# A change to a kernel

A Trainium2 kernel in raw Bass. Each change is traced through the code before it is run; then its result is given, and at the end why.

## The inputs

The reference program's inputs, by name, type and shape:

~~~text
L0_attn_x: float32 [1, 4096, 256]
L0_attn_ln_gamma: float32 [256]
L0_attn_ln_beta: float32 [256]
L0_attn_W_up: float32 [256, 256]
L0_attn_b_up: float32 [256]
L0_attn_conv_w: float32 [128, 1, 3]
L0_attn_conv_b: float32 [128]
L0_attn_W_delta: float32 [128, 128]
L0_attn_b_delta: float32 [128]
L0_attn_W_B: float32 [128, 64]
L0_attn_W_C: float32 [128, 64]
L0_attn_A_log: float32 [128, 64]
L0_attn_D: float32 [128]
L0_attn_W_down: float32 [128, 256]
L0_attn_b_down: float32 [256]
L0_ffn_gate: float32 [256, 8]
L0_ffn_experts_w1: float32 [8, 256, 1024]
L0_ffn_experts_w2: float32 [8, 1024, 256]
L0_ffn_experts_w3: float32 [8, 256, 1024]
~~~

## The kernel

This version passes the check below. Parts that the changes do not touch are left out, as marked.

~~~python
from contextlib import ExitStack
import numpy as np
import concourse.bass as bass
from concourse import mybir
P = 128
T, D, E, I, N = 4096, 256, 8, 1024, 64
NT = T // P
CH = 512
NC = T // CH
TC = CH // P
PAIRS = P // 2
QUADS = PAIRS // 4
PAIR_COUNT = NC * PAIRS
SLOT = P
FULL = 2 * T // SLOT
TILES = FULL + E - 1
KS = I // P
STEPS = KS // 2
SW = 2 * SLOT
WROW = 2 * 2 * P + D
BLOCKS = 2 * NT
BATCH = 4
BATCHES = BLOCKS // BATCH
TR = 4
H_RING, P_RING, B_RING, D_RING = 8, 8, 2, 4
EARLY_SETS, SETS = 3, 7
YH_RING = 6
# ... lines 28 to 37 stand in the diff
                  right=("pairs", 20),
                  exp=("delta", 2), ln=("delta", 3),
                  less=("delta", 4), sum=("delta", 5), round=("delta", 10), low=("delta", 11), store=("delta", 13),
                  stack=("delta", 17))
WORK_PARTS = dict(sum=4, conv=3, add=2, tanh=2, sigmoid=2)
BIAS_AT = 61
TURNING = 22
AGAIN_AT = (NC - 1) * PAIRS + 10
def turns_by_pair():
# ... lines 47 to 53 stand in the diff
        for j in range(STEPS):
            by_pair[first + STEP_PAIR[form][j]].append(("step", i, j))
            by_pair[first + OUT_PAIR[form][j]].append(("out", i, j))
    def next_free(s):
        return next(p for p in range(s, PAIR_COUNT) if sum(LOAD_OF[kind] for kind, i, j in by_pair[p]) <= 2)
    for c in range(NC):
        if c > 0:
            at = PAIRS * c + 6
            for h in range(2):
                at = next_free(at)
                by_pair[at].append(("down", c - 1, h))
        if c + 1 < NC:
# ... lines 66 to 73 left out
PAIR_OF = {t: s for s, here in enumerate(BY_PAIR) for t in here}
RESULTS_AT = min(PAIR_OF[("out", TILES - 1, STEPS - 1)] + 8, PAIR_COUNT - 1)
TURNS = [t for here in BY_PAIR for t in here if t[0] != "out"]
NUMBER = {t: i for i, t in enumerate(TURNS)}
def work_by_pair():
    work = [[] for _ in range(PAIR_COUNT)]
    for c in range(1, NC):
        for name, (kind, after) in WORK_AFTER.items():
            for r in range(WORK_PARTS.get(name, 1)):
                first = PAIRS * (c - 1) if kind == "pairs" else PAIR_OF[(kind, c, 0)]
                work[first + after + r].append((name, c, r))
    return work
WORK = work_by_pair()
def mamba_and_experts(nc, x, gam, bet, w_up, b_up, conv_w, conv_b, w_dl, b_dl, w_b2, w_c2, a_log,
                      dvec, w_dn, b_dn, gate, w_all, c_ident, c_upper, c_pick, c_win, c_first,
                      c_start, c_token, out):
    with ExitStack() as ctx:
        def sb(name, shape, dt=F32):
            return ctx.enter_context(nc.sbuf_tensor(name, shape, dt))
        def sem(name):
            return ctx.enter_context(nc.semaphore(name))
# ... lines 95 to 98 left out
        xn = sb("xn", [P, NT, D])
# ... lines 100 to 133 left out
        quarter = sb("quarter", [P, 4])
        rs2 = sb("rs2", [P, NT])
        route = sb("route", [P, 8, NT])
        row_i = sb("row_i", [P, TILES], I32)
        new_i = sb("new_i", [P, TILES], I32)
        live_i = sb("live_i", [P, TILES], I32)
        wup = hid[:, 0:2, :]
        upper, cpick = hid[:, 2, 0:P], hid[:, 2, P:P + 32]
        ones, first, start, token = (hid[:, 3, a:b] for a, b in ((0, P), (P, P + E), (P + E, P + E + TILES),
                                                                 (P + E + TILES, P + E + TILES + NT)))
        gsb = hid[:, 3, 2 * P - 2 * E:2 * P].rearrange("p (h e) -> p h e", h=2)
        w_in = ue[:, :, 0:P]
# ... lines 146 to 151 stand in the diff
        h_ring, p_ring = ring[:, 0:H_RING, :], ring[:, H_RING:H_RING + P_RING, :]
        b_ring = ring[:, H_RING + P_RING:H_RING + P_RING + B_RING, :]
        dl_ring = ring[:, H_RING + P_RING + B_RING:H_RING + P_RING + B_RING + D_RING, :]
        stat = ring[:, 14, 0:6 * NT].rearrange("p (n k) -> p n k", k=6)
        mv = ring[:, 14, 192:192 + 2 * NT].rearrange("p (n k) -> p n k", k=2)
        rs, ve, root, ve2, root2 = (ring[:, 14, 256 + NT * k:256 + NT * (k + 1)] for k in range(5))
        def small(k, n=NT * E):
            return ring[:, 16 + k // 2, (k % 2) * 256:(k % 2) * 256 + n]
        def columns(b):
            return (xg, o_sb)[b % 2][:, :, :].rearrange("p s c -> p (s c)").rearrange("p (n c) -> p n c", c=P)
        def hots(b):
            home = ring[:, 8 + 2 * (b % 2):10 + 2 * (b % 2), :].rearrange("p a t -> p (a t)")
# ... lines 164 to 188 left out
        banks = [ctx.enter_context(nc.psum_tensor(f"bank{i}", [P, 512], F32)) for i in range(8)]
        a_bank, du_bank, y_bank = banks[0:2], banks[2:4], banks[4]
        gu_bank, o_bank = banks[5:7], banks[7]
        def last_bank(c, h):
            return banks[2 * (c % 2) + h]
        def bank_of(turn):
            return gu_bank[NUMBER[turn] % 2]
        def product_bank(c, kind):
            return bank_of((kind, c, 0)) if c else banks[7]
        def half_banks(c):
            return banks[2:4] if c % 2 == 0 else gu_bank
        s_x = [sem(f"s_x{i}") for i in range(4)]
        s_first, s_cst, s_ones, s_mask, s_pick, s_xst = (sem(k) for k in ("s_first", "s_cst", "s_ones", "s_mask", "s_pick", "s_xst"))
        s_setup, s_aneg, s_norm1, s_yh, s_stat, s_root = (sem(k) for k in ("s_setup", "s_aneg", "s_norm1", "s_yh", "s_stat", "s_root"))
        s_xtr, s_xev, s_ytr, s_yev = (sem(k) for k in ("s_xtr", "s_xev", "s_ytr", "s_yev"))
        s_lr, s_lrev, s_logit, s_lcopy, s_lback = (sem(k) for k in ("s_lr", "s_lrev", "s_logit", "s_lcopy", "s_lback"))
        s_rt, s_rex, s_rex2, s_cnt, s_slot, s_table = (sem(k) for k in ("s_rt", "s_rex", "s_rex2", "s_cnt", "s_slot", "s_table"))
        s_equal, s_val, s_hot, s_perm, s_placed = (sem(k) for k in ("s_equal", "s_val", "s_hot", "s_perm", "s_placed"))
        s_gatew, s_tapset = sem("s_gatew"), sem("s_tapset")
        s_cv, s_cvs, s_taps, s_first_sum, s_tanh, s_sig, s_u, s_sr = (sem(k) for k in ("s_cv", "s_cvs", "s_taps", "s_first_sum", "s_tanh", "s_sig", "s_u", "s_sr"))
        s_dp, s_bc, s_bcev, s_sp, s_dlt, s_hi = (sem(k) for k in ("s_dp", "s_bc", "s_bcev", "s_sp", "s_dlt", "s_hi"))
# ... lines 210 to 212 left out
        s_sel, s_exp, s_bm, s_scan = (sem(k) for k in ("s_sel", "s_exp", "s_bm", "s_scan"))
# ... lines 214 to 232 left out
        def _(sp):
            sp.dma_start(ident[:, :], c_ident).then_inc(s_first, 16)
            sp.dma_start(gsb[:, :, :], gate.rearrange("(h p) e -> p h e", p=P)).then_inc(s_first, 16)
            sp.dma_start(token[:, :], c_token).then_inc(s_first, 16)
            sp.dma_start(cpick, c_pick).then_inc(s_first, 16)
            for q in range(4):
                sp.dma_start(xn[:, 8 * q:8 * q + 8, :],
                             x[0, 1024 * q:1024 * q + 1024, :].rearrange("(n p) c -> p n c", p=P)).then_inc(s_x[q], 16)
            for dst, src in ((upper, c_upper), (win[:, :], c_win.rearrange("(c n) w -> n c w", c=2)),
                             (first[:, :], c_first), (start[:, :], c_start),
# ... lines 243 to 248 left out
                sp.dma_start(dst, src).then_inc(s_cst, 16)
            for q in range(4):
                sp.wait_ge(s_norm1, 2 * q + 2)
                sp.dma_start(xn_d[1024 * q:1024 * q + 1024, :].rearrange("(n p) c -> p n c", p=P),
                             xn[:, 8 * q:8 * q + 8, :]).then_inc(s_xst, 16)
            def store_parts(c):
                sp.wait_ge(s_dlt, (c + 1) * KD)
                sp.dma_start(delta_d[:, cols(c)], stage("dlt")).then_inc(s_partd, 16)
                for n, name in enumerate(("hi", "lo")):
                    sp.dma_start(parts_d[n, :, cols(c)], stage(name)).then_inc(s_partd, 16)
            def load_stack(c):
                sp.wait_ge(s_partd, STORES * (c + 1))
                ge(sp, s_sel, PAIRS * (c - 1))
                for n in range(2):
                    sp.dma_start(stack[64 * n:64 * n + 64, c % 2, :, :].bitcast(F32),
                                 parts_d[n, :, cols(c)].rearrange("(j c) t -> c j t", c=64)).then_inc(s_stack[c % 2], 16)
            rows_at, is_new = {}, {}
            def load_weights(i, steps):
                if i not in rows_at:
                    rows_at[i] = sp.value_load(row_i[0:1, i:i + 1], min_val=0, max_val=(E - 1) * KS)
                    is_new[i] = sp.value_load(new_i[0:1, i:i + 1], min_val=0, max_val=1)
                slots = [2 * j + r for j in steps for r in range(2)]
                with sp.If(is_new[i] > 0):
                    for k in slots:
                        ge(sp, s_o, STEPS * (i - 1) + k // 2 + 1)
                        sp.dma_start(wring[:, k, :], w_all[bass.ds(rows_at[i] + k, 1), :, :].rearrange("a p c -> p (a c)")
                                     ).then_inc(s_w[k], 16)
                with sp.Else():
                    for k in slots:
                        ge(sp, s_o, STEPS * (i - 1) + k // 2 + 1)
                        sp.sem_inc(s_w[k], 16)
            def load_results(c):
                for m in range(2):
                    sp.dma_start(result_rows(c, m),
                                 results[m * T + c * CH:m * T + (c + 1) * CH, :].rearrange("(n p) c -> p n c", p=P)
# ... lines 284 to 289 stand in the diff
                    if name == "store":
# ... lines 291 to 300 stand in the diff
                if s == RESULTS_AT:
                    sp.wait_ge(s_o, STEPS * TILES)
                    sp.wait_ge(s_res, 16 * TILES)
                    for c in range(EARLY_SETS):
                        load_results(c)
                if s == AGAIN_AT:
                    sp.wait_ge(s_bm, (NC - 1) * PAIRS)
                    sp.wait_ge(s_hc, (NC - 1) * PAIRS)
                    sp.wait_ge(s_partd, STORES * NC)
                    sp.wait_ge(s_red, QUADS * (NC - 1) + 1)
                if s >= AGAIN_AT and (s - AGAIN_AT) % 5 == 0 and s < AGAIN_AT + 5 * NC:
                    c = (s - AGAIN_AT) // 5
                    sp.dma_start(x_again[c], x[0, cols(c), :].rearrange("(n p) c -> p n c", p=P)).then_inc(s_again, 16)
            sp.wait_ge(s_gated, NC)
            sp.wait_ge(s_carry, NC * QUADS)
            for c in range(EARLY_SETS, SETS):
                load_results(c)
            for c in range(NC):
                sp.wait_ge(s_fin, 2 * c + 2)
                sp.dma_start(out[0, cols(c), :].rearrange("(n p) c -> p n c", p=P), out_rows(c)).then_inc(s_st[c % 4], 16)
                if c + SETS < NC:
                    load_results(c + SETS)
            for k in range(4):
                sp.wait_ge(s_st[k], 16 * NC // 4)
# ... lines 325 to 335 stand in the diff
                pool.indirect_dma_start(xg[:, i % 2, :], None, xn_d,
                                        bass.IndirectOffsetOnAxis(source[:, i:i + 1], 0)).then_inc(s_xg, 16)
            def state_by_c(s):
                c = s // PAIRS
                if s % PAIRS == 0:
                    pool.wait_ge(s_bcev, 2 * c + 2)
                if s == 0:
                    pool.wait_ge(s_perm, BATCHES)
                pool.wait_ge(s_scan, s + 1)
                ge(pool, s_red, (s - P_RING) // 4 + 1)
                pool.tensor_tensor(p_ring[:, s % P_RING, :], h_ring[:, s % H_RING, :], of_chunk(c_rep, c, 2),
                                   ALU.mult).then_inc(s_hc, 1)
            def bias_rows(c):
                pool.wait_ge(s_xst, 16 * 4)
                rows = xn[:, c * TC:(c + 1) * TC, 0:D]
                pool.tensor_tensor(rows, rows, bdn[:, :].unsqueeze(1).broadcast_to([P, TC, D]), ALU.add).then_inc(s_bias, 1)
            def hidden(i, j):
                k = STEPS * i + j
# ... lines 354 to 361 left out
            def after_outs(here):
                for turn, i, k in here:
                    if turn == "out" and k == STEPS - 1:
                        scatter_results(i)
            def after_turns(here):
                for turn, i, k in here:
                    if turn == "rows" and i + 1 < TILES:
                        gather_rows(i + 1)
# ... lines 370 to 392 left out
                    pool.wait_ge(s_sp, KS_P * c + 6)
                    pool.tensor_tensor(stage("wm"), stage("wm"), stage("ex"), ALU.subtract).then_inc(s_dlt, 1)
                elif part == 2:
                    pool.wait_ge(s_dlt, base + 2)
                    pool.tensor_tensor(stage("dlt"), stage("dlt"), stage("wm"), ALU.subtract).then_inc(s_dlt, 1)
                else:
                    pool.wait_ge(s_dlt, base + 3)
                    pool.wait_ge(s_u, c + 1)
                    pool.tensor_tensor(stage("du"), stage("dlt"), stage("u"), ALU.mult).then_inc(s_dlt, 1)
            def low_part(c):
                pool.wait_ge(s_hi, c + 1)
# ... lines 404 to 425 stand in the diff
                    elif name == "silu":
                        silu_of_left(c)
                    elif name == "right":
                        gate_of_right(c)
                    elif name == "sum":
                        delta_sum(c, r)
                    elif name == "low":
                        low_part(c)
                if s % PAIRS == BIAS_AT:
                    bias_rows(s // PAIRS)
            state_by_c(PAIR_COUNT - 1)
# ... lines 437 to 442 left out
        def _(act):
            def pick_columns(part):
                chosen = cpick.rearrange("p (a c) -> p a c", c=2).unsqueeze(2).broadcast_to([P, QUADS, N, 2])
                return act.activation(pick[:, part * QUADS:(part + 1) * QUADS, :].rearrange("p a (n c) -> p a n c", c=2),
                                      chosen, ACT.Identity, scale=mask[:, part:part + 1])
# ... lines 448 to 450 left out
            def evict_x(c):
                act.wait_ge(s_xtr, c + 1)
                ge(act, s_logit, c - 1)
                for h in range(2):
                    ins = act.activation(colsT[c % 2][:, h, :], banks[2 * (c % 2) + h][:, :], ACT.Copy)
                ins.then_inc(s_xev, 1)
# ... lines 457 to 460 left out
            def make_taps():
                act.wait_ge(s_setup, 1)
                for tap in range(3):
                    act.activation(taps[:, tap, :], ident[:, :], ACT.Identity, scale=half[:, tap:tap + 1])
                act.activation(taps[:, 3, :], ident[:, :], ACT.Identity, scale=vec[:, 11:12]).then_inc(s_tapset, 1)
# ... lines 466 to 470 left out
            for c in range(NC):
                if c in roots:
                    first_root(roots[c])
                if c == 7:
                    act.wait_ge(s_stat, 35)
                    act.activation(root2, ve2, ACT.Sqrt).then_inc(s_root, 1)
                evict_x(c)
                if c:
                    evict_logits(c - 1)
                if c == 5:
                    make_taps()
# ... lines 482 to 488 stand in the diff
                if c < 2:
                    act.wait_ge(s_logit, NC - 1 + c)
                ge(act, s_lr, c - 1)
                for h in range(2):
                    ins = act.activation(colsT[c % 2][:, h, :], banks[h][:, :], ACT.Identity,
                                         bias=vec[:, 2 + h:3 + h], scale=vec[:, h:h + 1])
                ins.then_inc(s_yev, 1)
            def evict_halves(c):
                left, right = half_banks(c)
                act.wait_ge(s_lr, c + 1)
                act.activation(c_rep[:, c, 2:CH + 2], left[:, :], ACT.Identity, bias=vec[:, 4:5])
                if c < NC - 1:
                    act.activation(c_rep[:, c + 1, 0:2], left[:, CH - 2:CH], ACT.Identity, bias=vec[:, 4:5])
                act.activation(b_rep[:, cols(c)], right[:, :], ACT.Identity, bias=half[:, 4:5], scale=0.5).then_inc(s_lrev, 1)
            def evict_conv(c):
                act.wait_ge(s_cv, c + 1)
                act.activation(stage("cv"), product_bank(c, "conv")[:, :], ACT.Identity, bias=half[:, 3:4]).then_inc(s_cvs, 1)
            def tap_product(c, part):
                if part == 0:
                    act.wait_ge(s_partd, STORES * c)
                    act.wait_ge(s_lrev, c + 1)
                tap = 2 - part
                act.activation(stage(("cv", "thl", "thr")[part]), of_chunk(c_rep, c, tap), ACT.Identity,
                               bias=0.0 if part else half[:, 3:4], scale=half[:, tap:tap + 1]).then_inc(s_taps, 1)
# ... lines 513 to 518 left out
            def sigmoids(c, part):
                act.wait_ge(s_tanh, 2 * c + 1 + part)
                name = ("thl", "thr")[part]
                act.activation(stage(name), stage(name), ACT.Identity, bias=1.0).then_inc(s_sig, 1)
            def softplus(c, part):
# ... lines 524 to 527 left out
                elif part == 1:
                    act.wait_ge(s_sp, KS_P * c + 1)
                    act.activation(stage("ex"), stage("ex"), ACT.Exp, scale=-1.0).then_inc(s_sp, 1)
                elif part == 2:
                    act.wait_ge(s_sp, KS_P * c + 3)
                    act.activation(stage("wm"), stage("ex"), ACT.Identity, bias=1.0).then_inc(s_sp, 1)
                    act.activation(stage("ln"), stage("ex"), ACT.Ln, bias=1.0).then_inc(s_sp, 1)
                else:
                    act.wait_ge(s_sp, KS_P * c + 4)
                    act.activation(stage("wm"), stage("wm"), ACT.Identity, bias=-1.0).then_inc(s_sp, 1)
# ... lines 538 to 558 left out
            def tanh_and_up(i, j):
                k, bank = STEPS * i + j, bank_of(("step", i, j))
                act.wait_ge(s_gu, k + 1)
                ge(act, s_gt, k)
                act.activation(th[:, :], bank[:, 0:SW], ACT.Tanh, scale=0.5).then_inc(s_th, 1)
                ge(act, s_hid, k - 1)
                act.activation(ue[:, k % 2, :], bank[:, SW:2 * SW], ACT.Copy).then_inc(s_ue, 1)
            def evict_out(i):
                act.wait_ge(s_o, STEPS * (i + 1))
                if i == 0:
                    act.wait_ge(s_placed, 5)
                ge(act, s_res, 16 * i)
                act.activation(o_sb[:, i % 2, :], o_bank[:, 0:D], ACT.Identity, scale=weight[:, i:i + 1]).then_inc(s_oev, 1)
# ... lines 572 to 587 left out
            def outs(here):
                for turn, i, k in here:
                    if turn == "out" and k == STEPS - 1:
# ... lines 591 to 593 left out
            scale_rows(0)
            evict_logits(NC - 1)
            scale_rows(1)
            evict_columns(0)
            scale_rows(2)
            act.activation(a_neg[:, :], a_neg[:, :], ACT.Exp).then_inc(s_aneg, 1)
            evict_halves(0)
            evict_columns(1)
            evict_conv(0)
            for part in range(2):
                tanhs(0, part)
            for part in range(2):
                sigmoids(0, part)
            act.wait_ge(s_rex, 1)
            act.activation(small(4, NT), small(3, NT), ACT.Exp).then_inc(s_rex2, 1)
            evict_halves(1)
            evict_columns(2)
            scale_rows(3)
            softplus(0, 0)
            softplus(0, 1)
# ... lines 614 to 631 stand in the diff
                load_delta(s)
            for s in range(PAIR_COUNT):
                if s + D_RING - 1 < PAIR_COUNT:
                    load_delta(s + D_RING - 1)
                act.wait_ge(s_dl[s % D_RING], 16 * (s // D_RING + 1))
                ge(act, s_scan, s - 1)
                act.activation(a_bank[s % 2][:, :], dl_ring[:, s % D_RING, :], ACT.Exp,
                               scale=a_neg[:, s % PAIRS:s % PAIRS + 1]).then_inc(s_exp, 1)
                for name, c, r in WORK[s]:
                    if name == "conv":
                        tap_product(c, r)
                    elif name == "tanh":
# ... lines 644 to 646 left out
                    elif name in ("exp", "ln", "less"):
                        softplus(c, 1 + ("exp", "ln", "less").index(name))
# ... lines 649 to 658 left out
            for c in range(NC):
                act.wait_ge(s_f, c + 1)
                ge(act, s_fin, 2 * (c - 1))
                for h in range(2):
                    act.activation(last_bank(c, h)[:, :].rearrange("p (n c) -> p n c", c=D),
                                   half_rows(result_rows(c, 0), h), ACT.Tanh, scale=0.5).then_inc(s_tf, 1)
        @block.vector
        def _(v):
# ... lines 667 to 679 left out
            def stat_step(ins):
                n_st[0] += 1
                ins.then_inc(s_stat, 1)
# ... lines 683 to 689 left out
            for q in range(4):
                own = slice(8 * q, 8 * q + 8)
                v.wait_ge(s_x[q], 16)
                for n in range(8 * q, 8 * q + 8):
                    ins = v.bn_stats(stat[:, n, :], xn[:, n, :])
                stat_step(ins)
                for n in range(8 * q, 8 * q + 8):
                    ins = v.bn_aggr(mv[:, n, :], stat[:, n, :])
                stat_step(ins)
# ... lines 699 to 701 left out
                for n in range(8 * q, 8 * q + 8):
                    ins = v.tensor_scalar(xn[:, n, :], xn[:, n, :], mv[:, n, 0:1], rs[:, n:n + 1], ALU.subtract, ALU.mult)
                    if n % TC == TC - 1:
                        ins.then_inc(s_norm1, 1)
# ... lines 706 to 716 left out
            refine(rs2[:, :], root2, ve2)
            n_rt = [0]
            def link(ins):
                n_rt[0] += 1
                ins.then_inc(s_rt, 1)
# ... lines 722 to 730 left out
            descend = first[:, :].unsqueeze(1).broadcast_to([P, NT, E])
            for m in range(2):
                ins = v.tensor_copy(ne(lg)[:, 16 * m:16 * m + 16, :], gu_bank[m][:, :].rearrange("p (n k) -> p n k", k=32)[:, :, 0:E])
            link(ins)
# ... lines 735 to 770 left out
            link(v.tensor_copy(whole, slot_hi))
            link(v.tensor_scalar(whole, whole, P - 1, None, ALU.bitwise_and))
            link(v.tensor_copy(slot_lo, whole))
            link(v.tensor_tensor(slot_hi, slot_hi, slot_lo, ALU.subtract))
            v.wait_ge(s_rex2, 1)
            link(v.tensor_scalar(den, ratio, 1.0, None, ALU.add))
            link(v.reciprocal(den, den))
            link(v.tensor_scalar(prob[:, 0, :], den, 0.5, None, ALU.mult))
            v.tensor_tensor(prob[:, 1, :], prob[:, 0, :], ratio, ALU.mult)
            for k in range(2):
                ins = v.tensor_scalar(goal[:, k, :], token[:, :], float(k * T + 1), None, ALU.add)
            ins.then_inc(s_slot, 1)
# ... lines 783 to 789 stand in the diff
                                            ALU.is_equal, ALU.mult)
                else:
                    v.tensor_tensor(hots(b)[:, :, 1, :], blocks(slot_hi, b).unsqueeze(2).broadcast_to([P, BATCH, TILES]),
                                    tiles[:, :].unsqueeze(1).broadcast_to([P, BATCH, TILES]), ALU.is_equal).then_inc(s_equal, 1)
                v.tensor_tensor(columns(b), blocks(slot_lo, b).unsqueeze(2).broadcast_to([P, BATCH, P]),
                                iota[:, :].unsqueeze(1).broadcast_to([P, BATCH, P]), ALU.is_equal).then_inc(s_hot, 1)
            def placed():
                goals, weights = y_bank[:, 0:TILES], y_bank[:, TILES:2 * TILES]
                v.wait_ge(s_perm, BATCHES)
                v.tensor_scalar(place[:, :], goals, 0.5, None, ALU.is_lt).then_inc(s_placed, 1)
                v.tensor_copy(weight[:, :], weights)
                v.wait_ge(s_placed, 1)
                v.scalar_tensor_tensor(out=place[:, :], in0=tiles[:, :], scalar=beyond[:, :], in1=place[:, :],
                                       op0=ALU.add, op1=ALU.mult).then_inc(s_placed, 1)
                v.wait_ge(s_placed, 2)
                v.scalar_tensor_tensor(out=place[:, :], in0=goals, scalar=-1.0, in1=place[:, :],
                                       op0=ALU.add, op1=ALU.add).then_inc(s_placed, 1)
                v.wait_ge(s_placed, 3)
                v.tensor_copy(dest[:, :], place[:, :]).then_inc(s_placed, 1)
                v.wait_ge(s_placed, 4)
# ... lines 810 to 816 stand in the diff
            link(v.tensor_tensor(tl, start[:, :].unsqueeze(2).broadcast_to([P, TILES, E]),
                                 ends.unsqueeze(1).broadcast_to([P, TILES, E]), ALU.is_ge))
            link(v.tensor_reduce(te2, tl, AX.X, ALU.add))
            link(v.tensor_scalar(new, te2, float(E), None, ALU.is_lt))
            link(v.tensor_copy(live_i[:, :], new))
            link(v.tensor_scalar(te2, te2, float(E - 1), float(KS), ALU.min, ALU.mult))
            v.memset(new[:, 0:1], 1.0)
# ... lines 824 to 831 stand in the diff
                    v.wait_ge(s_bcev, 2 * c + 1)
                v.wait_ge(s_sel, s + 1)
                ge(v, s_scan, s - B_RING + 1)
                v.tensor_tensor(b_ring[:, s % B_RING, :], du_bank[s % 2][:, :], b_rep[:, cols(c)], ALU.mult).then_inc(s_bm, 1)
            def scan(s):
                q = s % PAIRS
                v.wait_ge(s_exp, s + 1)
                v.wait_ge(s_bm, s + 1)
                ge(v, s_hc, s - H_RING + 1)
                ge(v, s_carry, (s - H_RING) // 4 + 1)
                v.tensor_tensor_scan(out=h_ring[:, s % H_RING, :], data0=a_bank[s % 2][:, :],
                                     data1=b_ring[:, s % B_RING, :], initial=carry[:, q:q + 1],
                                     op0=ALU.mult, op1=ALU.add).then_inc(s_scan, 1)
            def gates(here):
                for turn, i, j in here:
                    if turn == "step":
                        k = STEPS * i + j
# ... lines 849 to 854 left out
                v.wait_ge(s_red, QUADS * (c + 1))
                v.wait_ge(s_sr, c + 1)
                v.tensor_tensor(sr[:, c % 2, :], y_bank[:, :], sr[:, c % 2, :], ALU.mult).then_inc(s_gated, 1)
            def add_rows(c, h):
                v.wait_ge(s_dn, 2 * c + h + 1)
                v.wait_ge(s_bias, c + 1)
                rows = xn[:, c * TC + 2 * h:c * TC + 2 * h + 2, 0:D]
                v.tensor_tensor(rows, rows, bank_of(("down", c, h))[:, :].rearrange("p (n c) -> p n c", c=D), ALU.add
                                ).then_inc(s_add, 1)
            for s in range(PAIR_COUNT):
                mult(s)
# ... lines 866 to 873 stand in the diff
                if s:
                    for turn, t, h in BY_PAIR[s - 1]:
                        if turn == "down":
                            add_rows(t, h)
            scan(PAIR_COUNT - 1)
            gates(BY_PAIR[PAIR_COUNT - 1])
            gate_chunk(NC - 1)
            def mix(c):
                chain = [last_bank(c, h)[:, :].rearrange("p (n c) -> p n c", c=D) for h in range(2)]
                v.wait_ge(s_add, 2 * c + 2)
                ge(v, s_st[c % 4], 16 * (c // 4))
# ... lines 885 to 888 left out
                for h in range(2):
                    v.wait_ge(s_mix, 4 * c + h + 1)
                    v.scalar_tensor_tensor(out=chain[h], in0=chain[h], scalar=0.5,
                                           in1=half_rows(xn[:, c * TC:(c + 1) * TC, :], h),
# ... lines 893 to 903 left out
        def _(pe):
            pe.wait_ge(s_first, 16 * FIRSTS)
            def transpose_chunk(src, n0, pair):
                for h in range(2):
                    for n in range(TC):
                        ins = pe.transpose(pair[h][:, n * P:(n + 1) * P], src[:, n0 + n, h * P:(h + 1) * P], ident[:, :])
                return ins
            def logits(c):
# ... lines 912 to 914 left out
                for h in range(2):
                    for n in range(TC):
                        ins = pe.matmul(bank[32 * n:32 * n + 32, 0:P], wide_gate[:, h, :], colsT[c % 2][:, h, n * P:(n + 1) * P],
                                        start=(h == 0), stop=(h == 1), skip_group_check=True)
                ins.then_inc(s_logit, 1)
# ... lines 920 to 925 left out
            for c in range(NC):
                pe.wait_ge(s_norm1, c + 1)
                ge(pe, s_xev, c - 1)
                transpose_chunk(xn, c * TC, banks[2 * (c % 2):2 * (c % 2) + 2]).then_inc(s_xtr, 1)
                if c > 0:
                    logits(c - 1)
                if c > 1:
                    logits_back(c - 2)
            def transpose_y(c):
                pe.wait_ge(s_yh, c + 1)
                if c == 0:
# ... lines 937 to 944 stand in the diff
                elif c == 1:
                    pe.wait_ge(s_rt, 1)
                ge(pe, s_lrev, c - 1)
                for m, bank in enumerate(half_banks(c)):
# ... lines 949 to 954 stand in the diff
                    pe.wait_ge(s_tapset, 1)
                    pe.wait_ge(s_lcopy, NC)
                    pe.wait_ge(s_lrev, c + 1)
                    for tap in range(3):
                        ins = pe.matmul(product_bank(c, kind)[:, :], taps[:, tap, :], of_chunk(c_rep, c, tap),
                                        start=(tap == 0), stop=(tap == 2))
                    ins.then_inc(s_cv, 1)
                    return
                if kind == "delta":
                    pe.wait_ge(s_u, c + 1)
                elif c == 0 and kind == "b":
                    pe.wait_ge(s_sp, 2)
                elif c == 0:
                    pe.wait_ge(s_bcev, 1)
                w = wdl[:, :] if kind == "delta" else wbc[:, "bc".index(kind), :]
# ... lines 970 to 977 stand in the diff
                                    start=(b == 0 and n == 0), stop=(b == BATCHES - 1 and n == BATCH - 1))
                ins.then_inc(s_perm, 1)
            pe.wait_ge(s_cst, 16 * CONSTS)
            logits(NC - 1)
            logits_back(NC - 2)
            transpose_y(0)
            logits_back(NC - 1)
            left_right(0)
            pe.wait_ge(s_cnt, 1)
            pe.wait_ge(s_ones, 1)
            pe.matmul(y_bank[:, 0:256], upper, small(7), start=True, stop=True)
            pe.matmul(y_bank[:, 256:512], ones[:, :], small(7), start=True, stop=True).then_inc(s_cnt, 1)
            transpose_y(1)
            product(0, "conv")
            left_right(1)
            transpose_y(2)
            pe.wait_ge(s_setup, 1)
# ... lines 995 to 1012 stand in the diff
            def if_live(tile, products, bank, done):
                if tile < FULL:
                    products().then_inc(done, 1)
                    return
                if tile not in live:
                    live[tile] = pe.value_load(live_i[0:1, tile:tile + 1], min_val=0, max_val=1)
                with pe.If(live[tile] > 0):
                    products().then_inc(done, 1)
                with pe.Else():
                    pe.matmul(bank[:, 0:2], ident[:, :], ident[:, 0:2], start=True, stop=True).then_inc(done, 1)
            def reduce_quad(q):
                i = q % QUADS
                pe.wait_ge(s_hc, 4 * q + 4)
                if q == 0:
                    pe.wait_ge(s_placed, 3)
# ... lines 1028 to 1031 left out
                for g in range(4):
                    ins = pe.matmul(y_bank[32 * g:32 * g + 32, :], win[:, 30 - 2 * i:62 - 2 * i],
                                    p_ring[:, (4 * q + g) % P_RING, :], start=False, stop=(i == QUADS - 1),
                                    skip_group_check=True)
                ins.then_inc(s_red, 1)
            def down(c, h):
                pe.wait_ge(s_gated, c + 1)
                for n in range(2):
                    ins = pe.matmul(bank_of(("down", c, h))[:, n * D:(n + 1) * D], sr[:, c % 2, (2 * h + n) * P:(2 * h + n + 1) * P],
                                    wdn[:, :], start=True, stop=True)
                ins.then_inc(s_dn, 1)
            def expert_out(k):
                i, r = k // STEPS, k % STEPS
# ... lines 1045 to 1047 left out
                def products():
                    for m in range(2):
                        ins = pe.matmul(o_bank[:, 0:D], hid[:, k % 4, m * SLOT:(m + 1) * SLOT], wring[:, 2 * r + m, 4 * P:WROW],
                                        start=(r == 0 and m == 0), stop=(r == STEPS - 1 and m == 1), skip_group_check=True)
                    return ins
                if_live(i, products, o_bank, s_o)
            def transpose_rows(i):
                bank = bank_of(("rows", i, 0))
                pe.wait_ge(s_xg, 16 * (i + 1))
                def products():
                    for h in range(2):
                        ins = pe.transpose(bank[:, h * SLOT:(h + 1) * SLOT], xg[:, i % 2, h * P:(h + 1) * P], ident[:, :])
                    return ins
                if_live(i, products, bank, s_tr)
            def gate_and_up(i, j):
# ... lines 1063 to 1066 left out
                    pe.wait_ge(s_w[k], 16 * (i + 1))
                def products():
                    for r in range(2):
                        for m in range(2):
                            for h in range(2):
                                ins = pe.matmul(bank[:, m * SW + r * SLOT:m * SW + (r + 1) * SLOT],
                                                wring[:, 2 * j + r, (2 * m + h) * P:(2 * m + h + 1) * P],
                                                xgT[:, i % 2, h, :], start=(h == 0), stop=(h == 1))
                    return ins
                if_live(i, products, bank, s_gu)
            def spread(s):
                c, g, i16 = s // PAIRS, s % 4, (s % PAIRS) // 4
                if s % PAIRS == 0:
                    pe.wait_ge(s_stack[c % 2], 32 * (c // 2 + 1))
                    pe.wait_ge(s_bcev, 2)
                ge(pe, s_bm, s - 1)
                pe.matmul(du_bank[s % 2][:, :], pick[:, QUADS * (g % 2) + i16, :], stack[:, c % 2, g // 2, :],
                          start=True, stop=True).then_inc(s_sel, 1)
            def bank_free(n):
                if n < 2:
                    pe.wait_ge(s_lrev, NC)
                    return
                kind, t, k = TURNS[n - 2]
                if kind == "step":
                    pe.wait_ge(s_gt, STEPS * t + k + 1)
                elif kind == "rows":
                    pe.wait_ge(s_xgT, t + 1)
                elif kind == "down":
                    pe.wait_ge(s_add, 2 * t + k + 1)
                elif kind == "delta":
                    pe.wait_ge(s_sp, KS_P * t + 2)
                else:
                    pe.wait_ge(s_bcev, 2 * t + 1 + "bc".index(kind))
            def turns(here):
                for turn in here:
                    kind, t, k = turn
                    if kind == "out":
                        expert_out(STEPS * t + k)
# ... lines 1105 to 1155 left out
~~~

## The check

Each version is built for the chip and then run in the instruction-level simulator with its race detector on. The run must end, and the outputs must be finite and agree with the reference within bounds. A version can fail by a data race, a semaphore race, a deadlock, NaN or inf, wrong values, a read of memory that it has not written, or a refusal by the build. The simulator fills memory that was never written with NaN and refuses most reads of bytes that still belong to an earlier tile.

## Change 1, to the kernel above

~~~diff
--- before.py
+++ after.py
@@ -28,10 +28,10 @@
 EPS = 1e-5
 F32, F32R, I32, U32 = mybir.dt.float32, mybir.dt.float32r, mybir.dt.int32, mybir.dt.uint32
 ALU, ACT, AX = mybir.AluOpType, mybir.ActivationFunctionType, mybir.AxisListType
-MOE_FIRST = 5
-PLACED_AT, GATHER_AT, WEIGHTS_AT = 1, 2, 1
+MOE_FIRST = 1
+SHARED = (1, 5, 7, 9, 11, 13, 15)
 LONG_TILES = 67
-LONG, SHORT = 7, 5
+LONG, SHORT, EXTRA = 7, 4, 18
 STEP_PAIR, OUT_PAIR, ROWS_PAIR = ((0, 2, 4, 5), (0, 1, 2, 3)), ((3, 6, 8, 8), (4, 4, 6, 6)), (6, 2)
 LOAD_OF = dict(step=4, out=2, rows=1, down=2, delta=2, b=2, c=2)
 WORK_AFTER = dict(conv=("pairs", 10), add=("pairs", 12), tanh=("pairs", 15), sigmoid=("pairs", 17), silu=("pairs", 19),
@@ -47,7 +47,8 @@
     by_pair = [[] for _ in range(PAIR_COUNT + 1)]
     by_pair[MOE_FIRST - 1].append(("rows", 0, 0))
     for i in range(TILES):
-        first = MOE_FIRST + LONG * min(i, LONG_TILES) + SHORT * max(i - LONG_TILES, 0)
+        full = min(i, LONG_TILES)
+        first = MOE_FIRST + LONG * full + EXTRA * full // LONG_TILES + SHORT * (i - full)
         form = int(i >= LONG_TILES)
         if i + 1 < TILES:
             by_pair[first + ROWS_PAIR[form]].append(("rows", i + 1, 0))
@@ -146,6 +147,8 @@
         wide_gate = gt[:, 0, 0:64].rearrange("p (h k) -> p h k", k=32)
         logits_T = th[:, :].rearrange("p (a t) -> p a t", a=2)
         yh = wring[:, :, :].rearrange("p k c -> p (k c)").rearrange("p (n c) -> p n c", c=D)
+        def yh_row(c):
+            return (YH_RING - 1 - c % YH_RING) * TC
         prob, slot_hi, slot_lo, goal = (route[:, 2 * k:2 * k + 2, :] for k in range(4))
         ring = arena[:, :].rearrange("p (r t) -> p r t", t=CH)
         colsT = (xgT[:, :, :, :].rearrange("p (x a) h t -> p x (a h t)", x=2), ring[:, 22:24, :])
@@ -284,6 +287,11 @@
                                  ).then_inc(s_ld[c], 16)
             store_parts(0)
             load_stack(0)
+            sp.wait_ge(s_table, 1)
+            sp.wait_ge(s_ytr, YH_RING)
+            load_weights(0, (0, 1))
+            sp.wait_ge(s_ytr, NC)
+            load_weights(0, (2, 3))
             for s in range(PAIR_COUNT):
                 c, at = s // PAIRS, s % PAIRS
                 for name, cc, r in WORK[s]:
@@ -291,10 +299,6 @@
                         store_parts(cc)
                     elif name == "stack":
                         load_stack(cc)
-                if s == WEIGHTS_AT:
-                    sp.wait_ge(s_ytr, NC)
-                    sp.wait_ge(s_table, 1)
-                    load_weights(0, range(STEPS))
                 for turn, i, j in BY_PAIR[s]:
                     if turn == "out" and i + 1 < TILES:
                         load_weights(i + 1, [j])
@@ -325,11 +329,11 @@
         @block.gpsimd
         def _(pool):
             def values_of_halves(b):
-                pool.wait_ge(s_equal, b // 2 + 1)
+                pool.wait_ge(s_equal, SHARED.index(b) + 1)
                 shape = [P, BATCH, TILES]
                 goals, weights = hots(b)[:, :, 0, :], hots(b)[:, :, 1, :]
                 pool.tensor_tensor(goals, weights, blocks(goal, b).unsqueeze(2).broadcast_to(shape), ALU.mult).then_inc(s_val, 1)
-                pool.wait_ge(s_val, 2 * (b // 2) + 1)
+                pool.wait_ge(s_val, 2 * SHARED.index(b) + 1)
                 pool.tensor_tensor(weights, weights, blocks(prob, b).unsqueeze(2).broadcast_to(shape), ALU.mult).then_inc(s_val, 1)
             def gather_rows(i):
                 ge(pool, s_tr, i)
@@ -404,22 +408,22 @@
                 pool.tensor_tensor(stage("lo").bitcast(F32R), stage("du"), stage("hi"), ALU.subtract).then_inc(s_dlt, 1)
             silu_of_left(0)
             gate_of_right(0)
+            pool.wait_ge(s_slot, 1)
+            values_of_halves(SHARED[0])
             for part in range(4):
                 delta_sum(0, part)
             low_part(0)
-            pool.wait_ge(s_slot, 1)
-            for b in range(1, BATCHES, 2):
+            for b in SHARED[1:]:
                 values_of_halves(b)
+            pool.wait_ge(s_placed, 5)
+            pool.wait_ge(s_xst, 16 * 4)
+            gather_rows(0)
             for s in range(PAIR_COUNT):
                 if s:
                     state_by_c(s - 1)
                     after_turns(BY_PAIR[s - 1])
                 if s > 1:
                     after_outs(BY_PAIR[s - 2])
-                if s == GATHER_AT:
-                    pool.wait_ge(s_placed, 5)
-                    pool.wait_ge(s_xst, 16 * 4)
-                    gather_rows(0)
                 for name, c, r in WORK[s]:
                     if name == "add":
                         add_taps(c, r)
@@ -482,7 +486,7 @@
             def scale_rows(c):
                 ge(act, s_ytr, c - YH_RING + 1)
                 for n in range(c * TC, (c + 1) * TC):
-                    ins = act.activation(yh[:, n % (YH_RING * TC), :], xn[:, n, :], ACT.Identity, scale=rs2[:, n:n + 1])
+                    ins = act.activation(yh[:, yh_row(c) + n % TC, :], xn[:, n, :], ACT.Identity, scale=rs2[:, n:n + 1])
                 ins.then_inc(s_yh, 1)
             def evict_columns(c):
                 act.wait_ge(s_ytr, c + 1)
@@ -614,18 +618,20 @@
             evict_b(0)
             softplus(0, 2)
             softplus(0, 3)
+            evict_columns(3)
             evict_halves(2)
-            evict_columns(3)
             evict_c(0)
             scale_rows(4)
             high_part(0)
+            evict_columns(4)
+            scale_rows(5)
             evict_halves(3)
-            evict_columns(4)
-            for c in range(5, NC):
-                scale_rows(c)
-                evict_halves(c - 1)
-                evict_columns(c)
-            evict_halves(NC - 1)
+            for c in range(4, NC):
+                if c + 1 < NC:
+                    evict_columns(c + 1)
+                if c + 2 < NC:
+                    scale_rows(c + 2)
+                evict_halves(c)
             act.wait_ge(s_setup, 2)
             act.wait_ge(s_slot, 1)
             for s in range(D_RING - 1):
@@ -783,7 +789,7 @@
             def one_hots(b):
                 v.wait_ge(s_slot, 1)
                 ge(v, s_perm, b - 1)
-                if b % 2 == 0:
+                if b not in SHARED:
                     for n in range(BATCH):
                         for m, rep in enumerate((goal, prob)):
                             v.tensor_scalar(hots(b)[:, n, m, :], tiles[:, :], blocks(slot_hi, b)[:, n:n + 1], blocks(rep, b)[:, n:n + 1],
@@ -810,7 +816,7 @@
                 v.tensor_scalar(source[:, :], dest[:, :], T - 1, None, ALU.bitwise_and).then_inc(s_placed, 1)
             v.wait_ge(s_aneg, 1)
             v.tensor_scalar(a_neg[:, :], a_neg[:, :], -1.0, None, ALU.mult).then_inc(s_setup, 1)
-            for b in range(BATCHES // 2):
+            for b in range(2):
                 one_hots(b)
             tl = ring[:, 12:14, :].rearrange("p a t -> p (a t)")[:, 0:TILES * E].rearrange("p (t e) -> p t e", e=E)
             te2, new = ring[:, 15, 0:TILES], ring[:, 15, P:P + TILES]
@@ -824,8 +830,9 @@
             link(v.tensor_tensor(new[:, 1:TILES], te2[:, 1:TILES], te2[:, 0:TILES - 1], ALU.not_equal))
             v.tensor_copy(row_i[:, :], te2)
             v.tensor_copy(new_i[:, :], new).then_inc(s_table, 1)
-            for b in range(BATCHES // 2, BATCHES):
+            for b in range(2, BATCHES):
                 one_hots(b)
+            placed()
             def mult(s):
                 c = s // PAIRS
                 if s % PAIRS == 0:
@@ -866,8 +873,6 @@
                 if s:
                     scan(s - 1)
                     gates(BY_PAIR[s - 1])
-                if s == PLACED_AT:
-                    placed()
                 c, at = s // PAIRS, s % PAIRS
                 if c and at == 5:
                     gate_chunk(c - 1)
@@ -937,8 +942,8 @@
                     pe.wait_ge(s_xev, NC - 1)
                 else:
                     pe.wait_ge(s_yev, c)
-                transpose_chunk(yh, (c % YH_RING) * TC, banks[0:2]).then_inc(s_ytr, 1)
-            def left_right(c):
+                transpose_chunk(yh, yh_row(c), banks[0:2]).then_inc(s_ytr, 1)
+            def left_right(c, between=()):
                 pe.wait_ge(s_yev, c + 1)
                 if c == 0:
                     pe.wait_ge(s_xev, NC)
@@ -949,6 +954,9 @@
                     for h in range(2):
                         ins = pe.matmul(bank[:, :], wup[:, h, m * P:(m + 1) * P], colsT[c % 2][:, h, :],
                                         start=(h == 0), stop=(h == 1))
+                    if m == 0:
+                        for b in between:
+                            place_batch(b)
                 ins.then_inc(s_lr, 1)
             def product(c, kind):
                 if kind == "conv":
@@ -970,8 +978,8 @@
                 pe.matmul(product_bank(c, kind)[:, :], w, stage("u"), start=True, stop=True).then_inc(s_dp if kind == "delta" else s_bc, 1)
             def place_batch(b):
                 pe.wait_ge(s_hot, b + 1)
-                if b % 2:
-                    pe.wait_ge(s_val, b + 1)
+                if b in SHARED:
+                    pe.wait_ge(s_val, 2 * SHARED.index(b) + 2)
                 for n in range(BATCH):
                     ins = pe.matmul(y_bank[:, 0:2 * TILES], columns(b)[:, n, :],
                                     hots(b)[:, n, :, :].rearrange("p a h -> p (a h)"),
@@ -995,18 +1003,20 @@
             product(0, "delta")
             left_right(2)
             product(0, "b")
+            place_batch(0)
             transpose_y(3)
             product(0, "c")
-            left_right(3)
-            placed_to = 0
-            for c in range(4, NC):
-                transpose_y(c)
-                left_right(c)
-                for b in range(placed_to, min(placed_to + 3, BATCHES)):
+            place_batch(1)
+            place_batch(2)
+            placed_to = 3
+            for c in range(3, NC):
+                if c + 1 < NC:
+                    transpose_y(c + 1)
+                left_right(c, range(placed_to, min(placed_to + 2, BATCHES)))
+                upto = min(placed_to + (5 if c == 5 else 4), BATCHES)
+                for b in range(placed_to + 2, upto):
                     place_batch(b)
-                placed_to += 3
-            for b in range(placed_to, BATCHES):
-                place_batch(b)
+                placed_to = upto
             pe.wait_ge(s_pick, 1)
             pe.wait_ge(s_table, 1)
             live = {}
~~~

### Trace

1. Hunks in order.
 - Schedule constants: MOE_FIRST 5→1, SHORT 5→4, EXTRA=18, new SHARED; PLACED_AT, GATHER_AT and WEIGHTS_AT go.
 - `first` spreads the 18 extra pairs over the 67 long tiles.
 - `yh_row` reverses the chunk order inside yh (wring).
 - SP loads tile 0's weights before the loop, in two halves.
 - Pool: SHARED indices for s_equal and s_val, `values_of_halves(1)` earlier, `gather_rows(0)` before the loop.
 - ACT: yh_row in `scale_rows`; evict_columns and scale_rows move ahead of evict_halves (banks 0-3, 5, 6; s_yev, s_yh, s_lrev).
 - Vector: `one_hots` uses SHARED, 2 batches before the table, `placed()` before the loop.
 - PE: yh_row; `left_right` takes batches between its halves; place_batch and transpose_y are reordered.

2. Schedule. Tile 0 starts at 1, and rows(0) is at pair 0. Tile 33: 1 + 231 + 594//67 = 240. Tile 67: 1 + 469 + 18 = 488. Tile 70: 488 + 12 = 500, with its last out at 506, under 512. RESULTS_AT becomes min(514, 511) = 511; the last scatter is issued by Pool at s=508, so SP's wait at 511 can be met.
 With SHORT=4, out(i,0) and step(i+1,0) share pair first+4. Step(i+1,0) needs weights that SP loads after out(i,0). Does the out come first? Tile i's entries are appended before tile i+1's, so out precedes step, unless lines 66-73, which are left out, reorder the list.

3. yh against the weights. wring holds 8 × 768 = 6144 floats, which is 24 rows of 256. `(YH_RING - 1 - c % YH_RING) * TC` gives chunk 0 rows 20-23, chunk 3 rows 8-11, chunk 5 rows 0-3, chunk 6 rows 20-23, chunk 7 rows 16-19. Weight slots 0-3 cover rows 0-11, which are chunks 3, 4 and 5. `sp.wait_ge(s_ytr, YH_RING)` is 6, so transposes 0 to 5 have read them. Slots 4-7 wait for s_ytr 8. `scale_rows(6)` waits s_ytr 1 and `scale_rows(7)` s_ytr 2, after chunks 0 and 1 were read. Row indices come after s_table. Both halves are sound.

4. Shared batches. Index 0 is b=1: Pool waits s_equal 1, then s_val 1; PE waits s_val 2. Index 1 is b=5: s_equal 2, s_val 3, PE 4. Index 6 is b=15: s_equal 7, s_val 13, PE 14. b=3 is now written wholly by Vector, followed on the same queue by the increment of s_hot. Vector's `ge(v, s_perm, b - 1)` keeps the two-deep hots and columns slots: b=3 waits s_perm 2, after batch 1 was consumed. Counts agree.

5. PE batch coverage. Batches 0, 1 and 2 come singly. c=3: between 3,4, then 5,6. c=4: 7,8, then 9,10. c=5: 11,12, then 13,14,15. c=6 and c=7: empty. All 16 are placed once, in order, into y_bank (bank 4), whereas left_right uses banks 2,3 or 5,6. No zero region is shared. The counts in y_bank were read before s_slot, which precedes s_hot 1.

6. Deadlock among the prologues. PE place_batch(0) needs Vector's one_hots(0), which needs s_rex2 from ACT, issued before ACT's evict_halves(1). place_batch(1) needs Pool's `values_of_halves(1)`, now ahead of delta_sum. place_batch(5) needs Pool past low_part(0), which waits for high_part(0) on ACT. Before that ACT needs transpose_y(3), left_right(2) and product c, all earlier on PE than batch 1.
 From there: evict_columns(4) waits s_ytr 5; evict_halves(3) waits s_lr 4, whose inner batches 3 and 4 are Vector's alone. c=4: left_right waits s_lrev 3, from evict_halves(2). c=7: left_right waits s_yev 8, from evict_columns(7), which waits s_ytr 8. No cycle appears in the printed lines.

7. Early gather. `gather_rows(0)` writes xg[:, 0], which columns(14) used. Pool waits s_placed 5, and placed() begins with `v.wait_ge(s_perm, BATCHES)`; PE's reads are done. xn_d is covered by s_xst 64.

8. Bank reuse after ACT's reorder. half_banks(6) = banks 2,3, read by `evict_halves(6)`. The same banks are du_bank, written by spread(0) into banks[2]. What holds spread(0) until evict_halves(6) has read?
 The old ACT loop at c=7 issued scale_rows(7), evict_halves(6), evict_columns(7), evict_halves(7). PE's left_right(7) waited `pe.wait_ge(s_yev, c + 1)`, s_yev 8, which evict_columns(7) posts after evict_halves(6) on ACT. The Trainium skill says ACT is strict FIFO, so that wait covered banks 2 and 3.
 The new ACT tail is: c=6: evict_columns(7), evict_halves(6); c=7: evict_halves(7). Now s_yev 8 is posted before evict_halves(6) starts.

9. Other waits PE has by then. left_right(7) also waits `ge(pe, s_lrev, c - 1)` = 6, which is evict_halves(5); evict_halves(6) brings 7. transpose_y(7) waits s_yev 7. After left_right(7) come s_pick 1 and s_table 1; s_table is Vector's, and the printed ACT code from scale_rows(0) through evict_halves(7) shows no s_pick increment behind evict_halves(6). spread(0) waits `s_stack[0]` 32, `s_bcev` 2 and nothing on s_bm. s_stack follows s_partd from chunk 0's delta, and s_bcev 2 is evict_c(0), issued by ACT long before. None implies s_lrev 7.
 `bank_free` does wait s_lrev NC, but only for turns 0 and 1. Rows(0) is now at pair 0, so that wait could protect spread(0) if PE issued the turns of pair 0 first. Lines 1105-1155, which hold that loop, are left out. In the printed parts spread has no such wait of its own.

10. Consequence. PE writing banks[2] with spread(0) and ACT reading banks[2] as `left` would have no ordering edge. In time, left_right(7) stands between and may give ACT long enough to finish, so values could well be right. A race detector judges edges. The Trainium skill states that two engines in one bank and quadrant at once raise PSUM_COLLISION.
 Bank 3 is written by spread(1), with the same missing edge if it too precedes bank_free. Banks 5 and 6 are protected by bank_free's s_lrev 8.

11. Weighing. The yh aliasing, the shared counts, the batch coverage and the prologue waits close. The order of out and step in the short tiles rests on an unseen list and looks right by append order. One place does not close: evict_halves(6) slipped behind evict_columns(7), removing the only printed edge that freed du_bank before spread(0). The likeliest result is a reported race on bank 2, PE write against ACT read; the doubt is whether the unseen loop waits for s_lrev 8 before spread(0).

Verdict before the run: it fails with a data race (chance of passing: 36 in 100).

### Result

The version failed with a data race.

~~~text
PsumBankConflict: PSUM bank conflict (core 0): Activation READ(bank2) and the earlier PE WRITE(bank2) both use PSUM bank 2, partitions 0-31, and nothing orders them: the earlier instruction is PE instruction #327 and engine Activation is only synchronized with PE instructions through #322.
Prior Instruction I-22894 :  PE Matmult wait:S[s_bcev]>=2 out=[dt.float32@bank2_set:[[512, 128], [1, 512]]] in=[dt.float32r@stack_set:[[2048, 128], [1, 512]], dt.float32r@pick_set:[[4096, 128], [1, 128]]] start_tensor_calc=True stop_tensor_calc=True tile_size=(128, 128) tile_position=(0, 0)  update:S[s_sel]++1
Current Instruction I-11795 : ACT Activation wait:S[s_lr]>=7 out=[dt.float32@c_rep_set+3086:[[4112, 128], [1, 512]]] in=[dt.float32@bank2_set:[[512, 128], [1, 512]], dt.float32@vec_set+4:[[12, 128], [1, 1]], 1, 0] func=ActivationFunctionType.Identity 
~~~

## Trying a fix

Steps 8 to 10 found this. PE #327 is `spread(0)`, with `s_bcev` 2 and bank2; the Activation read at `c_rep` offset 3086 = 6 * 514 + 2, behind `s_lr` 7, is `evict_halves(6)`. A repair must order both du banks' reads, `s_lrev` 7, before `spread(0)`.

~~~diff
--- before.py
+++ after.py
@@ -1018,4 +1018,5 @@
                     place_batch(b)
                 placed_to = upto
+            pe.wait_ge(s_lrev, NC - 1)
             pe.wait_ge(s_pick, 1)
             pe.wait_ge(s_table, 1)
~~~

`evict_halves(6)` posts the seventh `s_lrev` after its reads of banks 2 and 3, so PE's new wait frees them for `spread(0)` and `spread(1)`. ACT needs only `s_lr` 7 for it, already issued by PE, so no cycle arises. The eighth increment follows the seventh on ACT, so the count is safe. `bank_free` guards banks 5 and 6. The remaining risk is a later fault in the new tile schedule or in the left-out turn loop. Chance of passing: 82 in 100.

The patched version passed the check.

The run confirms that a PE wait for `s_lrev` 7 removes the race; the patched version was not run on a chip. It cures the fault and keeps the change. The forecast's "ACT needs only `s_lr` 7" names the read's own wait. Queue order also puts `evict_halves(6)` behind `evict_columns(7)`, which needs `s_ytr` 8; PE issues that in `transpose_y(7)`, ahead of `left_right(6)`, so no cycle arises there either. The new wait also orders whatever PE issues between it and `spread(0)` after those reads, which the banks do not require; a wait inside `spread` at `s == 0` would serve too.

## Why change 1 failed

The deciding rule, stated by the Trainium skill's page on PSUM and by the message, is that two engines in one bank and quadrant must be ordered. Before the change the order came from ACT's queue: `evict_halves(6)` stood ahead of the increment that `left_right(7)` waits for. On a chip an overlap raises PSUM_COLLISION and a reordered write corrupts the read; not run.

The trace in hindsight. The verdict before the run was right. Step 8 decided it, and step 9 closed the other printed waits. The doubt in steps 9 to 11 rested on the left-out PE loop: whether `bank_free`'s s_lrev wait comes before `spread(0)`. The message settles it: it reports that nothing orders the two, and a wait on s_lrev 8 by PE ahead of `spread(0)` would have ordered them. The single wait shown on #327 is no proof by itself, since the printed s_stack wait is not shown there either. Step 10's guess that ACT may finish in time gets no support: the message lists the PE write as the earlier access. Step 10's bank 3 race is likely but not named by the message; the patched version does not have it. Step 2's order of outs and steps leaned on left-out list code; the patched version keeps that schedule and passed.

To carry over. When a reorder moves an eviction behind another on the same engine, list every later access by another engine to the evicted PSUM bank's quadrants. Check that a wait ahead of each, direct or through other engines, still counts an increment posted after that eviction. Cover by queue order is sound only while the eviction stays ahead of the increment that is waited for.
